# Gated attention and feed-forward block with one-bit and full-precision weights

A Trainium2 kernel in raw Bass, and a series of changes to it. Each change is traced through the code, then its result is given.

The kernel runs 8 tiles of 128 rows through a masked softmax attention, a feed-forward layer with quantised activations and sign weights, a multi-head attention and a second feed-forward layer. Each compute engine has its own program with one loop per phase (`step_a`, `step_b`, `step_c` and the code behind them). Many working buffers have two slots chosen by `p = t % 2`, and the eight PSUM banks `PB[0]` to `PB[7]` are reused from phase to phase. Nothing but semaphores orders the engines: an instruction, or the last of a group of matmuls or transposes, raises a counter on completion, and its consumers wait for a computed count of it.

## The inputs

The reference program's inputs, by name, type and shape:

~~~text
x: float32 [8, 128, 256]
ctx_2048: float32 [8, 128, 256]
mask_BxS2_bk0: bool [8, 128]
mask_BxS2_ik0: int32 [8, 128]
g_xattn: float32 [2]
g_ffn: float32 [2]
L0_ffn_w1: float32 [1024, 256]
L0_ffn_w2: float32 [1024, 256]
L0_ffn_w3: float32 [256, 1024]
L1_xattn_Wq: float32 [256, 256]
L1_xattn_bq: float32 [256]
L1_xattn_Wk: float32 [256, 256]
L1_xattn_bk: float32 [256]
L1_xattn_Wv: float32 [256, 256]
L1_xattn_bv: float32 [256]
L1_xattn_Wo: float32 [256, 256]
L1_xattn_bo: float32 [256]
L1_xattn_ln_gamma: float32 [256]
L1_xattn_ln_beta: float32 [256]
L1_xattn_residual_scale: float32 []
L1_ffn_w_gate: float32 [1024, 256]
L1_ffn_w_up: float32 [1024, 256]
L1_ffn_w_down: float32 [256, 1024]
~~~

## The kernel

This version passes the check below. Parts that the changes do not touch are left out, as marked.

~~~python
import math
from contextlib import ExitStack
import concourse.bass as bass
from concourse import mybir
P = 128
NT = 8
D = 256
DC = D // P
FF = 1024
FC = FF // P
HALF = FF // 2
GS = 64
NH = 16
HD = D // NH
HB32 = 32
CT4 = P // HB32
HPC = P // HD
TG = 512
NG = NT * P // TG
TPG = TG // P
QB = 127.0
Q_EPS = 1e-5
LN_EPS = 1e-5
NEG = 1e30
MAGIC = 1.5 * 2.0 ** 23
CLIP = 50.0
EXP_HI = math.exp(CLIP)
EXP_LO = math.exp(-CLIP)
RES_MAX = 0.3
WARMUPS = 14
KV_PARTS = (("k", 0), ("v", 0), ("k", 1), ("k", 2), ("v", 1), ("k", 3), ("v", 2), ("v", 3))
KV_AT = (1, 2, 2, 3, 4, 5, 6, 7)
SIGN_ORDER = (0, 2, 4, 6, 1, 3, 5, 7)
SIGN_AT = {3: (0, 1, 2), 4: (3, 4), 5: (5, 6), 6: (7, 8), 7: (9, 10, 11)}
ABS_AT = {3: (0, 1), 4: (2, 3), 5: (4,), 6: (5, 6), 7: (7,)}
# ... lines 36 to 39 left out
ALU = mybir.AluOpType
ACT = mybir.ActivationFunctionType
AX = mybir.AxisListType
def live(u):
    return 0 <= u < NT
def need(eng, sem, value):
    if value > 0:
        eng.wait_ge(sem, value)
def pipeline(step, lag=1):
    for t in range(NT + lag):
        step(t, t % 2)
def gated_block(nc, x, ctx, ctx_t, mask_b, mask_i, scalars, w0_in, w3_0, wqkvo, bq, bk, bv, bo,
                gamma, beta, w1_in, wd_1, ident_in, heads_in, out):
    with ExitStack() as stack:
        def sb(name, shape, dt=F32):
            return stack.enter_context(nc.sbuf_tensor(name, shape, dt))
        def sem(name):
            return stack.enter_context(nc.semaphore(name))
        X = sb("X", [P, NT, D])
        CTX = sb("CTX", [P, NT, D])
        CTXT = sb("CTXT", [P, DC, NT * P])
        MASK8 = sb("MASK8", [P, NT, P], U8)
        KTA = sb("KTA", [P, NT, DC, P])
        MASKI = sb("MASKI", [P, NT], I32)
        SC_HI = sb("SC_HI", [P, NT])
        GATES = sb("GATES", [P, 5])
        TANHG = sb("TANHG", [P, 4])
        VG = sb("VG", [P, NT])
        ident = sb("ident", [P, P])
        HM = sb("HM", [P, HPC])
        ONES = sb("ONES", [P, P])
        WARM = sb("WARM", [P, 1])
        MHALF = sb("MHALF", [P, 1])
        WRAW = sb("WRAW", [P, 3, DC * FF])
        SGN = sb("SGN", [P, 3, DC * FF], F32R)
        ABSP = sb("ABSP", [P, NT + 4])
        ABSS = sb("ABSS", [P, 3])
        WSC = sb("WSC", [P, 3])
        WHI = sb("WHI", [P, 3, DC * FF], F32R)
        WLO = sb("WLO", [P, 3, DC * FF], F32R)
        WQK = sb("WQK", [P, 4, DC, D])
        BQ = sb("BQ", [P, DC])
        BK = sb("BK", [P, DC])
        BV = sb("BV", [P, D])
        BO = sb("BO", [P, D])
        GAM = sb("GAM", [P, D])
        BET = sb("BET", [P, D])
        RES = sb("RES", [P, 1])
        ST = sb("ST", [P, 2, 6])
        STA = sb("STA", [P, NT, 6])
        MVS = sb("MVS", [P, NT, 2])
        RSTD = sb("RSTD", [P, NT])
# ... lines 92 to 97 left out
        XH = sb("XH", [P, 2, D])
        HT = sb("HT", [P, 2, DC, P])
        QM = sb("QM", [P, 2, DC, 2, P])
        AB = QM[:].rearrange("p b c e n -> p (b c e) n")
        SM = AB[:, 0:2, :]
        NMX = sb("NMX", [P, 2])
        EX = AB[:, 2:4, :]
        SUM = sb("SUM", [P, 2])
        RC = sb("RC", [P, 1])
        RR = sb("RR", [P, 1])
        ET = AB[:, 4:6, :]
        NMB = sb("NMB", [P, NT])
        NEG1 = sb("NEG1", [P, 1])
        C127 = sb("C127", [P, 1])
        XN = sb("XN", [P, 2, D // GS, GS + 1])
        XSD = sb("XSD", [P, 2, 4])
        XR = sb("XR", [P, 4])
        XRS = sb("XRS", [P, 4])
        XV = sb("XV", [P, D // GS + 1, GS + 1])
        XW = sb("XW", [P, D + GS])
        XQ = sb("XQ", [P, 2, D])
        XQH = sb("XQH", [P, 2, DC, P], F32R)
        XQL = sb("XQL", [P, 2, DC, P], F32R)
        SIL = sb("SIL", [P, 2, HALF])
        HBQ = sb("HBQ", [P, 4, FF])
        HB = sb("HB", [P, 2, FF // GS, GS + 1])
        MASKB = HBQ[:, 0, :].rearrange("p (t n) -> p t n", t=NT)
        HSD = sb("HSD", [P, 2, FF // GS])
        HR = sb("HR", [P, 2, FF // GS])
        HQ = HBQ[:, 2:4, :]
        HQH = sb("HQH", [P, FC, P], F32R)
        HQL = sb("HQL", [P, FC, P], F32R)
        V1 = sb("V1", [P, 2, NH, HB32])
        SEL = sb("SEL", [P, 2 * CT4, HB32])
        SPREAD = sb("SPREAD", [P, 2 * DC, P])
        VA = CTX
        PAR = sb("PAR", [P, 2])
        BQM = sb("BQM", [P, DC, 2])
        PR = HBQ[:].rearrange("p (b a) n -> p b (a n)", b=2)
        RD = sb("RD", [P, P // 2])
        C_OUT = HB[:].rearrange("p b g s -> p (b g s)")[:, 0:6 * D].rearrange("p (k n) -> p k n",
                                                                              k=6)
        OT, DL, XD, PV, D1, D2 = (C_OUT[:, k, :] for k in range(6))
        HTH = SGN[:, 0, :].rearrange("p (c n) -> p c n", c=DC)
        HTL = SGN[:, 1, :].rearrange("p (c n) -> p c n", c=DC)
        GUH = SGN[:, 2, 0:2 * TG].rearrange("p (b n) -> p b n", b=2)
        GUL = SGN[:, 2, 2 * TG:4 * TG].rearrange("p (b n) -> p b n", b=2)
        SG = SIL
        GU = QM[:].rearrange("p b c e n -> p b (c e n)")
        PB = [stack.enter_context(nc.psum_tensor(f"PB{i}", [P, 512], F32)) for i in range(8)]
        def sgn(m, c, a, b):
            return SGN[:, m, c * FF + a:c * FF + b]
        def sgn3(j):
            return SGN[:, 2, j * D:(j + 1) * D]
        def up_down(j):
            return (lambda W: W[:, 0:2, :].rearrange("p m (c n) -> p m c n", c=DC)[
                        :, :, :, j * P:(j + 1) * P],
                    lambda W: W[:, 2, j * D:(j + 1) * D])
        def wcol(W, m, c, j):
            return W[:, m, c * FF + j * P:c * FF + (j + 1) * P]
        def wdown(W, j):
            return W[:, 2, j * D:(j + 1) * D]
        def down_bank(g, k):
            return PB[((4, 7), (5, 6))[g % 2][k // 2]][:, (k % 2) * D:(k % 2 + 1) * D]
        def h_part(p, half):
            g = HALF // GS
            return HB[:, p, half * g:(half + 1) * g, 0:GS]
        def flat(W):
            return W[:].rearrange("p m n -> p (m n)")
        def head_at(h):
            c, j, e = h // HPC, h % HPC // 2, h % 2
            return j * 4 * P + (2 * c + e) * P
# ... lines 170 to 205 left out
        def _(sp):
# ... lines 207 to 232 left out
            sp.wait_ge(w_sgn, NT)
            sp.wait_ge(w_abs1, NT)
            sp.dma_start(WRAW[:, 0:2, :].rearrange("p m (c n) -> p m c n", c=DC),
                         w1_in.rearrange("m c p n -> p m c n")).then_inc(ld["w1"], 16)
# ... lines 237 to 246 left out
        def _(pool):
            nc.gpsimd.memset(MHALF[:], -0.5).then_inc(set_pool, 1)
            nc.gpsimd.memset(ONES[:], 1.0).then_inc(set_pool, 1)
            nc.gpsimd.memset(NEG1[:], -1.0).then_inc(set_pad, 1)
            nc.gpsimd.memset(C127[:], QB).then_inc(set_pad, 1)
            nc.gpsimd.memset(XN[:, :, :, GS:], Q_EPS).then_inc(set_pad, 1)
            nc.gpsimd.memset(HB[:, :, :, GS:], Q_EPS).then_inc(set_pad, 1)
            nc.gpsimd.memset(XV[:, D // GS:, :], 0.0).then_inc(set_pad, 1)
            nc.gpsimd.memset(V1[:], 0.0).then_inc(set_pool, 1)
            nc.gpsimd.memset(SEL[:], 0.0).then_inc(set_pool, 1)
            pool.wait_ge(set_pool, 4)
            for r in range(2 * CT4):
                nc.gpsimd.memset(SEL[:, r, r:r + 1], 1.0).then_inc(set_pool, 1)
            nc.gpsimd.memset(SEL[:, 0, 2 * CT4:], 1.0).then_inc(set_pool, 1)
            def rstd(t, m):
                pool.wait_ge(ve_ready, m + 3)
                nc.gpsimd.tensor_tensor(RSTD[:, bass.ds(t, 1)], MVS[:, bass.ds(t, 1), 1],
                                        MHALF[:], ALU.pow).then_inc(rstd_ready, 1)
            pool.wait_ge(set_pool, 1)
            def half_rstd(half):
                ts = slice(half * NT // 2, (half + 1) * NT // 2)
                pool.wait_ge(ve_ready, half + 1)
                nc.gpsimd.tensor_tensor(RSTD[:, ts], MVS[:, ts, 1],
                                        MHALF[:].broadcast_to([P, NT // 2]), ALU.pow
                                        ).then_inc(rstd_ready, 1)
            def norm_a(t, p):
                pool.wait_ge(xt_done, t - 1)
                pool.wait_ge(ln_done, t)
                pool.wait_ge(rstd_ready, 1 if t < NT // 2 else 2)
                nc.gpsimd.tensor_scalar(XH[:, p, :], X[:, t, :], MVS[:, t, 0:1],
                                        RSTD[:, t:t + 1], ALU.subtract, ALU.mult
                                        ).then_inc(ln_done, 1)
            def x_offset(t):
                nc.gpsimd.tensor_tensor(NMB[:, t:t + 1], MVS[:, t, 0:1], NEG1[:], ALU.mult
                                        ).then_inc(nm_x, 1)
                pool.wait_ge(nm_x, 2 * t + 1)
                pool.wait_ge(rstd_ready, t + 3)
                nc.gpsimd.tensor_tensor(NMB[:, t:t + 1], NMB[:, t:t + 1], RSTD[:, t:t + 1],
                                        ALU.mult).then_inc(nm_x, 1)
# ... lines 286 to 292 left out
            def x_view(buf):
                return buf.rearrange("p (g s) -> p g s", s=GS)
            def x_factor(t):
                pool.wait_ge(b_xd, 5 * t + 2)
                nc.gpsimd.tensor_tensor(XRS[:], XR[:], C127[:].broadcast_to([P, D // GS]),
                                        ALU.mult).then_inc(b_xd, 1)
            def x_scale(t, p):
                x_factor(t)
                pool.wait_ge(b_xd, 5 * t + 3)
                nc.gpsimd.tensor_tensor(XV[:, 0:D // GS, 0:GS], XN[:, p, :, 0:GS],
                                        XRS[:].unsqueeze(2).broadcast_to(x_groups), ALU.mult
                                        ).then_inc(b_xd, 1)
            def x_quantised(t, p):
                pool.wait_ge(b_xd, 5 * t + 5)
                pool.wait_ge(xt_done, NT + t - 1)
                nc.gpsimd.tensor_tensor(x_view(XQ[:, p, :]), x_view(XW[:, 0:D]),
                                        XSD[:, p, :].unsqueeze(2).broadcast_to(x_groups),
                                        ALU.mult).then_inc(b_xq, 1)
            def step_a(t, p):
                if t in (6, 7):
                    x_quantised(t - 6, t - 6)
                if t in (5, 6):
                    x_scale(t - 5, t - 5)
                if t >= 2 and live(t + 2):
                    norm_a(t + 2, p)
                if live(t - 2):
                    rstd(t - 2, t - 2)
                    x_offset(t - 2)
            half_rstd(0)
            norm_a(2, 0)
            norm_a(3, 1)
            half_rstd(1)
            pool.wait_ge(set_pad, 5)
            for t in range(NT + 2):
                step_a(t, t % 2)
            pool.wait_ge(ld["ident"], 16)
            for c in range(DC):
                for half in range(2):
                    spread_rows(c, half)
            def halves(buf, p, half):
                return buf[:, p, half * HALF:(half + 1) * HALF].rearrange("p (g s) -> p g s",
                                                                          s=GS)
            def spread(buf, p, half):
                g = HALF // GS
                return buf[:, p, half * g:(half + 1) * g].unsqueeze(2).broadcast_to([P, g, GS])
            def scale_h(t, p, half):
                pool.wait_ge(b_r, 2 * t + half + 1)
                h = h_part(p, half)
                nc.gpsimd.tensor_tensor(h, h, spread(HR, p, half), ALU.mult).then_inc(b_v, 1)
            def quantised_h(t, p, half):
                need(pool, b_ht, 2 * t - 3 + half)
                pool.wait_ge(b_w, 4 * t + 2 * half + 2)
                nc.gpsimd.tensor_tensor(halves(HQ, p, half), h_part(p, half),
                                        spread(HSD, p, half), ALU.mult).then_inc(b_hq, 1)
            def w_lo_slice(j):
                pool.wait_ge(w_hi, 2 * j + 2)
                for part in up_down(j):
                    nc.gpsimd.tensor_tensor(part(WLO), part(WRAW), part(WHI).bitcast(F32),
                                            ALU.subtract).then_inc(w_lo, 1)
# ... lines 352 to 402 left out
            pool.wait_ge(set_pool, 3)
            pool.wait_ge(c_vo, 4)
            v_tile(0, 0)
            rstd(NT - 2, 2 * NT - 2)
# ... lines 407 to 416 left out
        def _(dve):
            def stats_sum(t, p, m):
                dve.wait_ge(x_done, m + 1)
                nc.vector.bn_stats(ST[:, p, :], X[:, t, :]).then_inc(st_done, 1)
            def stats_mean(t, p, m):
                dve.wait_ge(st_done, m + 1)
                nc.vector.bn_aggr(MVS[:, t, :], ST[:, p, :]).then_inc(mv_ready, 1)
            def stats_eps(t, m):
                dve.wait_ge(mv_ready, m + 1)
                nc.vector.tensor_scalar(MVS[:, t, 1:2], MVS[:, t, 1:2], LN_EPS, None, ALU.add
                                        ).then_inc(ve_ready, 1)
            def stats(t, p, m):
                stats_sum(t, p, m)
                stats_mean(t, p, m)
                stats_eps(t, m)
            def norm(t, p, stage):
                n = t + stage * NT
                need(dve, xt_done, n - 1)
                if stage == 0:
                    dve.wait_ge(rstd_ready, 1)
                else:
                    dve.wait_ge(rstd_ready, n - NT + 3)
                nc.vector.tensor_scalar(XH[:, p, :], X[:, t, :], MVS[:, bass.ds(t, 1), 0],
                                        RSTD[:, bass.ds(t, 1)], ALU.subtract, ALU.mult
                                        ).then_inc(ln_done, 1)
            def stats_half(half):
                ts = range(half * NT // 2, (half + 1) * NT // 2)
                dve.wait_ge(ld[("x", "x2")[half]], 16)
                for t in ts:
                    nc.vector.bn_stats(STA[:, t, :], X[:, t, :]).then_inc(st_in, 1)
                for t in ts:
                    dve.wait_ge(st_in, t + 1)
                    nc.vector.bn_aggr(MVS[:, t, :], STA[:, t, :]).then_inc(mv_in, 1)
                dve.wait_ge(mv_in, ts[-1] + 1)
                th = slice(ts[0], ts[-1] + 1)
                nc.vector.tensor_scalar(MVS[:, th, 1], MVS[:, th, 1], LN_EPS, None, ALU.add
                                        ).then_inc(ve_ready, 1)
            def gate_rows():
                dve.wait_ge(set_dve, 2)
                dve.wait_ge(set_act, 1)
                nc.vector.tensor_scalar(VG[:], VG[:], -0.5, TANHG[:, 0:1], ALU.is_gt, ALU.mult
                                        ).then_inc(set_a, 1)
            stats_half(0)
            dve.wait_ge(ld["mask"], 16)
            nc.vector.tensor_scalar(MASKB, MASK8[:], -1.0, NEG, ALU.add, ALU.mult
                                    ).then_inc(set_dve, 1)
            norm(0, 0, 0)
            norm(1, 1, 0)
            dve.wait_ge(set_dve, 1)
            nc.vector.tensor_reduce(VG[:], MASKB, AX.X, ALU.max).then_inc(set_dve, 1)
            def step_a(t, p):
                if live(t):
                    dve.wait_ge(a_sc, t + 1)
                    need(dve, a_ex, t - 1)
                    nc.vector.scalar_tensor_tensor(
                        out=SM[:, p, :], in0=PB[2 + p][:, 0:P], scalar=1.0 / math.sqrt(D),
                        in1=MASKB[:, t, :], op0=ALU.mult, op1=ALU.add).then_inc(a_mk, 1)
                if live(t - 1):
                    dve.wait_ge(a_ex, t)
# ... lines 476 to 482 left out
                if live(t):
                    dve.wait_ge(a_mk, t + 1)
                    nc.vector.tensor_reduce(NMX[:, p:p + 1], SM[:, p, :], AX.X, ALU.max,
                                            negate=True).then_inc(a_mx, 1)
                if live(t - 1):
                    dve.wait_ge(a_rc, 2 * t)
                    dve.wait_ge(a_ro, t)
                    nc.vector.scalar_tensor_tensor(
                        out=X[:, t - 1, :], in0=PB[7 - p][:, 0:D], scalar=RR[:],
                        in1=X[:, t - 1, :], op0=ALU.mult, op1=ALU.add).then_inc(x_done, 1)
                if live(t - 2):
                    stats_mean(t - 2, p, t - 2)
                if live(t - 1):
                    stats_sum(t - 1, 1 - p, t - 1)
                if live(t - 2):
                    stats_eps(t - 2, t - 2)
                if t == 0:
                    stats_half(1)
                    gate_rows()
                if t - 1 in KV_AT:
                    for n in range(len(KV_PARTS)):
                        if KV_AT[n] == t - 1 and KV_PARTS[n][0] == "v":
# ... lines 505 to 509 left out
                for k in ABS_AT.get(t, ()):
                    nc.vector.tensor_reduce(ABSP[:, k:k + 1], flat(WRAW)[:, k * 512:(k + 1) * 512],
                                            AX.X, ALU.add, apply_absolute_value=True
                                            ).then_inc(w_abs1, 1)
                if t in (5, 6):
                    x_round(t - 5)
                if t in (4, 5):
                    x_absmax(t - 4, t - 4)
                    x_recip(t - 4)
                if t == NT - 1:
                    dve.wait_ge(w_abs1, NT)
                    nc.vector.tensor_reduce(ABSS[:, 0:2],
                                            ABSP[:, 0:NT].rearrange("p (m k) -> p m k", m=2), AX.X,
                                            ALU.add).then_inc(wsum, 1)
                    lo_x(0, 0)
                    dve.wait_ge(wsum, 2)
                    nc.vector.tensor_scalar(WSC[:, 0:2], PB[2][:, 0:2], 1.0 / (D * FF * QB), None,
                                            ALU.mult).then_inc(wsc, 1)
            def v_out(n):
                i = KV_PARTS[n][1]
                dve.wait_ge(c_kv, n + 1)
                nc.vector.tensor_copy(VA[:, 2 * i:2 * i + 2, :],
                                      PB[5][:].rearrange("p (t n) -> p t n", t=2)
                                      ).then_inc(c_vo, 1)
            def x_absmax(t, p):
                dve.wait_ge(xn_done, t + 1)
                need(dve, b_xq, t - 1)
                nc.vector.tensor_reduce(XSD[:, p, :], XN[:, p, :, :], AX.X, ALU.max,
                                        apply_absolute_value=True).then_inc(b_xd, 1)
            def x_recip(t):
                dve.wait_ge(b_xd, 5 * t + 1)
                nc.vector.reciprocal(XR[:], XSD[:, t % 2, :]).then_inc(b_xd, 1)
            def x_round(t):
                dve.wait_ge(b_xd, 5 * t + 4)
                need(dve, b_xq, t)
                nc.vector.tensor_scalar(XW[:], XV[:, :, 0:GS], MAGIC, -MAGIC, ALU.add, ALU.add
                                        ).then_inc(b_xd, 1)
            def lo_x(t, p):
                dve.wait_ge(b_xh, t + 1)
                nc.vector.tensor_tensor(XQL[:, p, :, :].rearrange("p c n -> p (c n)"),
                                        PB[4][:, 0:D],
                                        XQH[:, p, :, :].rearrange("p c n -> p (c n)").bitcast(F32),
                                        ALU.subtract).then_inc(b_xl, 1)
            for t in range(NT + 2):
                step_a(t, t % 2)
            def h_groups(half):
                return slice(half * HALF // GS, (half + 1) * HALF // GS)
            def h_view(buf):
                return buf.rearrange("p (g s) -> p g s", s=GS)
            def h_product(t, p, half):
                n = 2 * t + half
                dve.wait_ge(b_sil, n + 1)
                need(dve, b_hq, n - 3)
                nc.vector.scalar_tensor_tensor(
                    out=h_part(p, half), in0=h_view(PB[2 * half + 1][:]), scalar=WSC[:, 1:2],
                    in1=h_view(SIL[:, half, :]), op0=ALU.mult, op1=ALU.mult).then_inc(b_h, 1)
            def h_absmax(t, p, half):
                dve.wait_ge(b_h, 2 * t + half + 1)
                nc.vector.tensor_reduce(HSD[:, p, h_groups(half)], HB[:, p, h_groups(half), :],
                                        AX.X, ALU.max, apply_absolute_value=True
                                        ).then_inc(b_am, 1)
            def h_recip(t, p, half):
                dve.wait_ge(b_am, 2 * t + half + 1)
                nc.vector.reciprocal(HR[:, p, h_groups(half)], HSD[:, p, h_groups(half)]
                                     ).then_inc(b_r, 1)
            def update_b(u, p):
                dve.wait_ge(b_y, 2 * u + 2)
                nc.vector.scalar_tensor_tensor(
                    out=X[:, u, :], in0=PB[7][:, 0:D], scalar=WSC[:, 2:3], in1=X[:, u, :],
                    op0=ALU.mult, op1=ALU.add).then_inc(x_done, 1)
            def lo_h(u, k):
                dve.wait_ge(b_hh, 2 * u + k + 1)
                js = slice(4 * k, 4 * k + 4)
                nc.vector.tensor_tensor(HQL[:, js, :].rearrange("p c n -> p (c n)"), PB[5 + k][:],
                                        HQH[:, js, :].rearrange("p c n -> p (c n)").bitcast(F32),
                                        ALU.subtract).then_inc(b_hl, 1)
            def down_scale():
                dve.wait_ge(wsum3, 2)
                nc.vector.tensor_scalar(WSC[:, 2:3], PB[7][:, D:D + 1], 1.0 / (D * FF * QB),
                                        TANHG[:, 2:3], ALU.mult, ALU.mult).then_inc(wsc3, 1)
            def step_b(t, p):
                u = t + 2
                if live(u):
                    x_absmax(u, p)
                    x_recip(u)
                h_product(t, p, 0)
                if t == 1:
                    down_scale()
                h_absmax(t, p, 0)
                h_recip(t, p, 0)
                if live(t - 1):
                    lo_h(t - 1, 0)
                if live(t - 2):
                    update_b(t - 2, p)
                if live(t + 1):
# ... lines 605 to 619 left out
                    dve.wait_ge(w_abs, 4)
                    nc.vector.tensor_reduce(ABSS[:, 2:3], ABSP[:, NT:NT + 4], AX.X, ALU.add
                                            ).then_inc(wsum3, 1)
                prepare_c(t)
            def prepare_c(t):
                if t == 3:
                    dve.wait_ge(ld["bias"], 16 * 7)
                    nc.vector.tensor_reduce(PAR[:], HM[:].rearrange("p (j e) -> p e j", e=2), AX.X,
                                            ALU.add).then_inc(set_q, 1)
                    nc.vector.tensor_scalar(SC_HI[:], MASKI[:], 0.5, None, ALU.is_gt
                                            ).then_inc(set_dve, 1)
                    nc.vector.tensor_scalar(RES[:], GATES[:, 4:5], 0.0, RES_MAX, ALU.max, ALU.min
                                            ).then_inc(set_dve, 1)
                if t == 4:
                    dve.wait_ge(set_q, 1)
                    nc.vector.tensor_tensor(BQM[:], BQ[:].unsqueeze(2).broadcast_to([P, DC, 2]),
                                            PAR[:].unsqueeze(1).broadcast_to([P, DC, 2]), ALU.mult
                                            ).then_inc(set_q, 1)
                    dve.wait_ge(set_dve, 4)
                    nc.vector.tensor_scalar(SC_HI[:], SC_HI[:], EXP_HI, EXP_LO, ALU.mult, ALU.max
                                            ).then_inc(set_dve, 1)
                    nc.vector.tensor_scalar(BO[:], BO[:], RES[:], None, ALU.mult
                                            ).then_inc(set_dve, 1)
                if t == 5:
                    nc.vector.tensor_scalar(GAM[:], GAM[:], TANHG[:, 1:2], None, ALU.mult
                                            ).then_inc(set_dve, 1)
                    nc.vector.tensor_scalar(BET[:], BET[:], TANHG[:, 1:2], None, ALU.mult
                                            ).then_inc(set_c, 1)
                if t >= 6:
                    norm(t - 6, t - 6, 2)
            dve.wait_ge(wsc, 1)
            pipeline(step_b, lag=0)
            dve.wait_ge(set_dve, 7)
            lo_h(NT - 1, 0)
            update_b(NT - 2, 0)
# ... lines 655 to 658 left out
            def gu_d(n):
                b = n % 2
                dve.wait_ge(d_sil, n + 1)
                nc.vector.tensor_tensor(GU[:, b, :], SG[:, b, :], PB[2 * b + 1][:], ALU.mult
                                        ).then_inc(d_g, 1)
# ... lines 664 to 682 left out
            def step_c(t, p):
# ... lines 684 to 694 left out
                if live(t - 1):
                    dve.wait_ge(c_sp, t)
                    dve.wait_ge(c_pc, t)
                    nc.vector.tensor_tensor(OT, PV, PB[7][:, D:2 * D], ALU.mult
                                            ).then_inc(c_o, 1)
                if live(t):
                    dve.wait_ge(c_ex, 4 * t + 4)
                    nc.vector.tensor_scalar(PR[:, p, :], PR[:, p, :], SC_HI[:, bass.ds(t, 1)],
                                            EXP_LO, ALU.min, ALU.max).then_inc(c_p, 1)
                if live(t - 3):
                    lo_d(t - 3)
# ... lines 706 to 708 left out
                if live(t - 1):
                    dve.wait_ge(c_dl, t)
                    need(dve, c_d1, t - 1)
                    nc.vector.scalar_tensor_tensor(
                        out=DL, in0=PB[5][:, 0:D], scalar=RES[:], in1=BO[:],
                        op0=ALU.mult, op1=ALU.add).then_inc(c_de, 1)
                    dve.wait_ge(c_de, t)
                    nc.vector.bn_stats(ST2[:], DL).then_inc(c_st, 1)
                    dve.wait_ge(c_st, t)
                    nc.vector.bn_aggr(MV2[:], ST2[:]).then_inc(c_mv, 1)
                    dve.wait_ge(c_mv, t)
                    need(dve, c_of, t - 1)
# ... lines 721 to 730 left out
            def update_d(g):
                for k in range(TPG):
# ... lines 733 to 737 left out
                    nc.vector.scalar_tensor_tensor(
                        out=X[:, t, :], in0=down_bank(g, k), scalar=TANHG[:, 3:4],
                        in1=X[:, t, :], op0=ALU.mult, op1=ALU.add).then_inc(x_done, 1)
            for n in range(2, NG * FC):
                gu_d(n)
# ... lines 743 to 753 left out
        def _(act):
# ... lines 755 to 759 left out
            def warm(func):
                nc.scalar.activation(WARM[:], TANHG[:, 0:1], func).then_inc(set_act, 1)
                warm.count += 1
                act.wait_ge(set_act, warm.count)
            warm.count = 1
            def copy_ht(t, p, bank, ready, used, done, base=0):
                act.wait_ge(ready, t + base + 1)
                need(act, used, t - 1)
                nc.scalar.copy(HT[:, p, :, :].rearrange("p c n -> p (c n)"), PB[bank][:, 0:D]
                               ).then_inc(done, 1)
            def sign_slice(k):
                if k < NT:
                    k = SIGN_ORDER[k]
                s = slice(k * 2 * D, (k + 1) * 2 * D)
                nc.scalar.activation(flat(SGN)[:, s], flat(WRAW)[:, s], ACT.Sign
                                     ).then_inc(w_sgn, 1)
            def abs_w3(k):
                s = slice(k * 2 * D, (k + 1) * 2 * D)
                nc.scalar.activation(WHI[:, 2, s], WRAW[:, 2, s], ACT.Abs,
                                     accum_out=ABSP[:, NT + k:NT + k + 1]).then_inc(w_abs, 1)
            def k_out(n):
                i = KV_PARTS[n][1]
# ... lines 782 to 785 left out
                nc.scalar.activation(KTA[:, 4 * g:4 * g + 4, hc, :],
                                     PB[4][:].rearrange("p (t n) -> p t n", t=4),
                                     ACT.Identity, bias=BK[:, hc:hc + 1]).then_inc(c_ko, 1)
            def norm_x(t, p):
                act.wait_ge(nm_x, 2 * t + 2)
                need(act, b_xd, 5 * (t - 2) + 4)
                nc.scalar.activation(XN[:, p, :, 0:GS],
                                     X[:, t, :].rearrange("p (g s) -> p g s", s=GS), ACT.Identity,
                                     bias=NMB[:, t:t + 1], scale=RSTD[:, t:t + 1]
                                     ).then_inc(xn_done, 1)
            def hi_x(t, p):
                act.wait_ge(xt_done, t + NT + 1)
                need(act, b_gu, 2 * (t - 1))
                nc.scalar.copy(XQH[:, p, :, :].rearrange("p c n -> p (c n)"), PB[4][:, 0:D]
                               ).then_inc(b_xh, 1)
            def step_a(t, p):
                if live(t):
                    act.wait_ge(a_mx, t + 1)
                    need(act, a_te, t - 1)
                    need(act, a_rc, 2 * t - 2)
                    nc.scalar.activation(EX[:, p, :], SM[:, p, :], ACT.Exp,
                                         bias=NMX[:, p:p + 1], accum_out=SUM[:, p:p + 1]
                                         ).then_inc(a_ex, 1)
                    act.wait_ge(a_te, t + 1)
                    need(act, a_ro, t - 1)
                    nc.scalar.copy(ET[:, p, :], PB[2 + p][:, P:2 * P]).then_inc(a_et, 1)
                if live(t + 2):
                    copy_ht(t + 2, p, p, xt_done, a_sc, a_ht)
                if t == NT - 1:
                    hi_x(0, 0)
                if t - 1 in KV_AT:
                    for n in range(len(KV_PARTS)):
                        if KV_AT[n] == t - 1 and KV_PARTS[n][0] == "k":
                            k_out(n)
                if t == 3:
                    act.wait_ge(ld["w0"], 16)
                    act.wait_ge(ld["w0b"], 16)
                if t == 6:
                    act.wait_ge(ld["w3"], 16)
                if 3 <= t <= 5:
                    norm_x(t - 3, (t - 3) % 2)
                for k in SIGN_AT.get(t, ()):
                    sign_slice(k)
            copy_ht(0, 0, 0, xt_done, a_sc, a_ht)
            copy_ht(1, 1, 1, xt_done, a_sc, a_ht)
            act.wait_ge(set_pad, 5)
            for t in range(NT):
                step_a(t, t % 2)
            def hi_slice(j):
                if j == 0:
                    act.wait_ge(ld["w1"], 16)
                    act.wait_ge(ld["wd"], 16)
                for part in up_down(j):
                    nc.scalar.copy(part(WHI), part(WRAW)).then_inc(w_hi, 1)
            def q_out(t):
                act.wait_ge(set_q, 2)
# ... lines 842 to 849 left out
            def silu(t, half):
                act.wait_ge(b_gu, 2 * t + half + 1)
                need(act, b_h, 2 * t + half - 1)
                nc.scalar.activation(SIL[:, half, :], PB[2 * half][:], ACT.Silu,
                                     scale=WSC[:, 0:1]).then_inc(b_sil, 1)
            def round_h(t, p, half):
                h = h_part(p, half)
                act.wait_ge(b_v, 2 * t + half + 1)
                nc.scalar.activation(h, h, ACT.Copy, bias=MAGIC, scale=QB).then_inc(b_w, 1)
                act.wait_ge(b_w, 4 * t + 2 * half + 1)
                nc.scalar.activation(h, h, ACT.Copy, bias=-MAGIC).then_inc(b_w, 1)
            def hi_h(u, k):
                act.wait_ge(b_ht, 2 * u + k + 1)
                need(act, b_y, 2 * u + k - 1)
                nc.scalar.copy(HQH[:, 4 * k:4 * k + 4, :].rearrange("p c n -> p (c n)"),
                               PB[5 + k][:]).then_inc(b_hh, 1)
            def step_b(t, p):
                silu(t, 0)
                if t == 0:
                    abs_w3(0)
                    abs_w3(1)
                if live(t - 1):
                    round_h(t - 1, 1 - p, 1)
                    hi_h(t - 1, 0)
                if live(t + 1):
                    hi_x(t + 1, 1 - p)
                else:
                    copy_ht(0, 0, 4, xt_done, c_q, c_ht, 2 * NT)
                silu(t, 1)
                if t == 0:
                    abs_w3(2)
                    abs_w3(3)
# ... lines 882 to 888 left out
            def hi_d(u):
                act.wait_ge(d_t, u + 1)
                nc.scalar.copy(HTH[:, :, bass.ds(u * P, P)],
                               PB[6][:, D:2 * D].rearrange("p (c n) -> p c n", c=DC)
                               ).then_inc(d_hh, 1)
# ... lines 894 to 898 left out
            def values_out(u):
                act.wait_ge(c_pv, u + 1)
                need(act, c_o, u)
                nc.scalar.copy(PV, PB[6][:, 0:D]).then_inc(c_pc, 1)
            def centred(u):
                act.wait_ge(c_of, u + 1)
                need(act, c_d2, u)
                nc.scalar.activation(D1, DL, ACT.Identity, bias=OFF2[:], scale=RSTD2[:]
                                     ).then_inc(c_d1, 1)
# ... lines 908 to 937 left out
            def silu_d(n):
                b = n % 2
                act.wait_ge(d_gu, n + 1)
                nc.scalar.activation(SG[:, b, :], PB[2 * b][:], ACT.Silu).then_inc(d_sil, 1)
            def hi_gu(n):
                act.wait_ge(d_g, n + 1)
                nc.scalar.copy(GUH[:, n % 2, :], GU[:, n % 2, :]).then_inc(d_gh, 1)
# ... lines 945 to 960 left out
        def _(pe):
# ... lines 962 to 966 left out
            def transpose_x(src, bank, done):
                for c in range(DC):
                    mm = nc.tensor.transpose(PB[bank][:, c * P:(c + 1) * P],
                                             src[:, c * P:(c + 1) * P], ident[:])
                mm.then_inc(done, 1)
            def xt_a(t, p):
                pe.wait_ge(ln_done, t + 1)
                need(pe, a_ht, t - 1)
                transpose_x(XH[:, p, :], p, xt_done)
            def scores_a(t, p):
                pe.wait_ge(a_ht, t + 1)
                need(pe, a_et, t - 1)
                for c in range(DC):
                    mm = nc.tensor.matmul(PB[2 + p][:, 0:P], HT[:, p, c, :],
                                          CTXT[:, c, bass.ds(t * P, P)],
                                          start=(c == 0), stop=(c == DC - 1))
                mm.then_inc(a_sc, 1)
            def transpose_xq(t, p):
                pe.wait_ge(b_xq, t + 1)
                need(pe, b_xl, t)
                transpose_x(XQ[:, p, :], 4, xt_done)
            def step_a(t, p):
                if t + 1 == NT // 2:
                    pe.wait_ge(ld["ctxt2"], 16)
                if live(t + 1):
                    scores_a(t + 1, 1 - p)
                if live(t):
                    pe.wait_ge(a_ex, t + 1)
                    nc.tensor.transpose(PB[2 + p][:, P:2 * P], EX[:, p, :], ident[:]
                                        ).then_inc(a_te, 1)
                if live(t + 2):
                    xt_a(t + 2, p)
                if t == NT - 1:
                    pe.wait_ge(c_ko, 4)
                    transpose_xq(0, 0)
                if live(t):
                    pe.wait_ge(a_et, t + 1)
                    if t == NT // 2:
                        pe.wait_ge(ld["ctx2"], 16)
                    need(pe, x_done, t - 1)
                    nc.tensor.matmul(PB[6 + p][:, 0:D], ET[:, p, :], CTX[:, t, :],
                                     start=True, stop=True).then_inc(a_ro, 1)
                if t == NT - 1:
                    pe.wait_ge(wsum, 1)
                    pe.wait_ge(a_mk, NT - 1)
                    nc.tensor.matmul(PB[2][:, 0:2], ONES[:], ABSS[:, 0:2], start=True, stop=True
                                     ).then_inc(wsum, 1)
                for n in range(len(KV_PARTS)):
                    if KV_AT[n] == t:
                        kv(n)
            def kv(n):
                what, i = KV_PARTS[n]
                if n == 0:
                    pe.wait_ge(ld["kv"], 16)
                if n == 3:
                    pe.wait_ge(ld["ctxt2"], 16)
                if what == "k":
                    need(pe, c_ko, i)
                    hc, g = i % DC, i // DC
                    for c in range(DC):
                        mm = nc.tensor.matmul(PB[4][:], WQK[:, 1, c, hc * P:(hc + 1) * P],
                                              CTXT[:, c, g * 512:(g + 1) * 512],
                                              start=(c == 0), stop=(c == DC - 1))
                else:
                    need(pe, c_vo, i)
                    for k in range(2):
                        for c in range(DC):
                            mm = nc.tensor.matmul(
                                PB[5][:, k * D:(k + 1) * D],
                                CTXT[:, c, (2 * i + k) * P:(2 * i + k + 1) * P],
                                WQK[:, 2, c, :], start=(c == 0), stop=(c == DC - 1))
                mm.then_inc(c_kv, 1)
            xt_a(0, 0)
            xt_a(1, 1)
            pe.wait_ge(ld["ctxt"], 16)
            scores_a(0, 0)
            pe.wait_ge(ld["ctx"], 16)
            for t in range(NT):
                step_a(t, t % 2)
            pe.wait_ge(a_et, NT)
            pe.wait_ge(a_mk, NT)
            pe.wait_ge(ld["qk"], 32)
            def gate_up(t, p, half):
                need(pe, b_h, 2 * t + half - 1)
                if t == 0:
                    pe.wait_ge(w_sgn, 4 * (half + 1))
                a, b = half * HALF, (half + 1) * HALF
                for m in range(2):
                    for c in range(DC):
                        for k, part in enumerate((XQH, XQL)):
                            mm = nc.tensor.matmul(
                                PB[2 * half + m][:], part[:, p, c, :], sgn(m, c, a, b),
                                start=(c == 0 and k == 0), stop=(c == DC - 1 and k == 1))
                mm.then_inc(b_gu, 1)
            def down_b(u, k):
                if u == 0 and k == 0:
# ... lines 1063 to 1083 left out
            def xt_c(t, p):
                pe.wait_ge(ln_done, t + 1 + NT)
                need(pe, c_qm, 4 * t)
                transpose_x(XH[:, p, :], 4, xt_done)
# ... lines 1088 to 1095 left out
            def step_b(t, p):
                pe.wait_ge(b_xl, t + 1)
                gate_up(t, p, 0)
                if t == 0:
                    pe.wait_ge(wsc, 1)
                    pe.wait_ge(c_vo, 4)
                if t == 1:
                    pe.wait_ge(wsum3, 1)
                    nc.tensor.matmul(PB[7][:, D:D + 1], ONES[:], ABSS[:, 2:3], start=True,
                                     stop=True).then_inc(wsum3, 1)
                if live(t - 1):
                    transpose_hq(t - 1, 1 - p, 0)
                if live(t + 1):
                    transpose_xq(t + 1, 1 - p)
                else:
                    pe.wait_ge(b_xl, NT)
                    xt_c(0, 0)
                if live(t - 2):
# ... lines 1114 to 1256 left out
def kernel(**inputs):
# ... lines 1258 to 1262 left out
    args = [nc.dram_tensor(n, a.shape, mybir.dt.from_np(a.dtype), kind="ExternalInput").ap()
            for n, a in arrays.items()]
    out = nc.dram_tensor("out_dram", (NT, P, D), F32, kind="ExternalOutput").ap()
# ... lines 1266 to 1270 left out
    def up(w):
        return w.T.reshape(DC, P, w.shape[0])
    def down(w):
        return w.T.reshape(FC, P, D)
# ... lines 1275 to 1298 left out
~~~

## The check

Each version is built for the chip and then run in the instruction-level simulator with its race detector on. The run must end, and the outputs must be finite and agree with the reference within bounds. A version can fail by a data race (a PSUM bank conflict among them), a semaphore race, a deadlock, NaN or inf, wrong values, a read of memory that it has not written, or a refusal by the build. The simulator fills memory that was never written with NaN and refuses most reads of bytes that still belong to an earlier tile.

## Change 1, to the kernel above

~~~diff
--- before.py
+++ after.py
@@ -516,15 +516,8 @@
                 if t in (4, 5):
                     x_absmax(t - 4, t - 4)
                     x_recip(t - 4)
-                if t == NT - 1:
-                    dve.wait_ge(w_abs1, NT)
-                    nc.vector.tensor_reduce(ABSS[:, 0:2],
-                                            ABSP[:, 0:NT].rearrange("p (m k) -> p m k", m=2), AX.X,
-                                            ALU.add).then_inc(wsum, 1)
+                if t == NT:
                     lo_x(0, 0)
-                    dve.wait_ge(wsum, 2)
-                    nc.vector.tensor_scalar(WSC[:, 0:2], PB[2][:, 0:2], 1.0 / (D * FF * QB), None,
-                                            ALU.mult).then_inc(wsc, 1)
             def v_out(n):
                 i = KV_PARTS[n][1]
                 dve.wait_ge(c_kv, n + 1)
@@ -647,6 +640,12 @@
                                             ).then_inc(set_c, 1)
                 if t >= 6:
                     norm(t - 6, t - 6, 2)
+            dve.wait_ge(w_abs1, NT)
+            nc.vector.tensor_reduce(ABSS[:, 0:2], ABSP[:, 0:NT].rearrange("p (m k) -> p m k", m=2),
+                                    AX.X, ALU.add).then_inc(wsum, 1)
+            dve.wait_ge(wsum, 2)
+            nc.vector.tensor_scalar(WSC[:, 0:2], PB[5][:, 0:2], 1.0 / (D * FF * QB), None, ALU.mult
+                                    ).then_inc(wsc, 1)
             dve.wait_ge(wsc, 1)
             pipeline(step_b, lag=0)
             dve.wait_ge(set_dve, 7)
@@ -793,11 +792,6 @@
                                      X[:, t, :].rearrange("p (g s) -> p g s", s=GS), ACT.Identity,
                                      bias=NMB[:, t:t + 1], scale=RSTD[:, t:t + 1]
                                      ).then_inc(xn_done, 1)
-            def hi_x(t, p):
-                act.wait_ge(xt_done, t + NT + 1)
-                need(act, b_gu, 2 * (t - 1))
-                nc.scalar.copy(XQH[:, p, :, :].rearrange("p c n -> p (c n)"), PB[4][:, 0:D]
-                               ).then_inc(b_xh, 1)
             def step_a(t, p):
                 if live(t):
                     act.wait_ge(a_mx, t + 1)
@@ -811,8 +805,6 @@
                     nc.scalar.copy(ET[:, p, :], PB[2 + p][:, P:2 * P]).then_inc(a_et, 1)
                 if live(t + 2):
                     copy_ht(t + 2, p, p, xt_done, a_sc, a_ht)
-                if t == NT - 1:
-                    hi_x(0, 0)
                 if t - 1 in KV_AT:
                     for n in range(len(KV_PARTS)):
                         if KV_AT[n] == t - 1 and KV_PARTS[n][0] == "k":
@@ -826,11 +818,17 @@
                     norm_x(t - 3, (t - 3) % 2)
                 for k in SIGN_AT.get(t, ()):
                     sign_slice(k)
+            def hi_x(t, p):
+                act.wait_ge(xt_done, t + NT + 1)
+                need(act, b_gu, 2 * (t - 1))
+                nc.scalar.copy(XQH[:, p, :, :].rearrange("p c n -> p (c n)"), PB[4][:, 0:D]
+                               ).then_inc(b_xh, 1)
             copy_ht(0, 0, 0, xt_done, a_sc, a_ht)
             copy_ht(1, 1, 1, xt_done, a_sc, a_ht)
             act.wait_ge(set_pad, 5)
             for t in range(NT):
                 step_a(t, t % 2)
+            hi_x(0, 0)
             def hi_slice(j):
                 if j == 0:
                     act.wait_ge(ld["w1"], 16)
@@ -981,10 +979,6 @@
                                           CTXT[:, c, bass.ds(t * P, P)],
                                           start=(c == 0), stop=(c == DC - 1))
                 mm.then_inc(a_sc, 1)
-            def transpose_xq(t, p):
-                pe.wait_ge(b_xq, t + 1)
-                need(pe, b_xl, t)
-                transpose_x(XQ[:, p, :], 4, xt_done)
             def step_a(t, p):
                 if t + 1 == NT // 2:
                     pe.wait_ge(ld["ctxt2"], 16)
@@ -996,9 +990,6 @@
                                         ).then_inc(a_te, 1)
                 if live(t + 2):
                     xt_a(t + 2, p)
-                if t == NT - 1:
-                    pe.wait_ge(c_ko, 4)
-                    transpose_xq(0, 0)
                 if live(t):
                     pe.wait_ge(a_et, t + 1)
                     if t == NT // 2:
@@ -1006,11 +997,6 @@
                     need(pe, x_done, t - 1)
                     nc.tensor.matmul(PB[6 + p][:, 0:D], ET[:, p, :], CTX[:, t, :],
                                      start=True, stop=True).then_inc(a_ro, 1)
-                if t == NT - 1:
-                    pe.wait_ge(wsum, 1)
-                    pe.wait_ge(a_mk, NT - 1)
-                    nc.tensor.matmul(PB[2][:, 0:2], ONES[:], ABSS[:, 0:2], start=True, stop=True
-                                     ).then_inc(wsum, 1)
                 for n in range(len(KV_PARTS)):
                     if KV_AT[n] == t:
                         kv(n)
@@ -1041,8 +1027,14 @@
             pe.wait_ge(ld["ctxt"], 16)
             scores_a(0, 0)
             pe.wait_ge(ld["ctx"], 16)
+            def transpose_xq(t, p):
+                pe.wait_ge(b_xq, t + 1)
+                need(pe, b_xl, t)
+                transpose_x(XQ[:, p, :], 4, xt_done)
             for t in range(NT):
                 step_a(t, t % 2)
+            pe.wait_ge(c_ko, 4)
+            transpose_xq(0, 0)
             pe.wait_ge(a_et, NT)
             pe.wait_ge(a_mk, NT)
             pe.wait_ge(ld["qk"], 32)
@@ -1097,8 +1089,11 @@
                 pe.wait_ge(b_xl, t + 1)
                 gate_up(t, p, 0)
                 if t == 0:
+                    pe.wait_ge(wsum, 1)
+                    pe.wait_ge(c_vo, 4)
+                    nc.tensor.matmul(PB[5][:, 0:2], ONES[:], ABSS[:, 0:2], start=True, stop=True
+                                     ).then_inc(wsum, 1)
                     pe.wait_ge(wsc, 1)
-                    pe.wait_ge(c_vo, 4)
                 if t == 1:
                     pe.wait_ge(wsum3, 1)
                     nc.tensor.matmul(PB[7][:, D:D + 1], ONES[:], ABSS[:, 2:3], start=True,
~~~

The change moves `transpose_xq(0, 0)`, `hi_x(0, 0)`, `lo_x(0, 0)` and the `ABSS`-to-`WSC` scale computation later, with the scale matmul now writing `PB[5]` inside `step_b`. Two things are to be checked: whether `PB[5][:, 0:2]` is written after the last `v_out` read and read before its next overwrite, and whether the waits on `b_xh`, `b_xl`, `wsum` and `wsc` can all be met in the new order.

Each of the four value parts raises `c_vo` once, with the `v_out` copy that reads `PB[5]`. `step_b` at `t == 0` has `pe.wait_ge(c_vo, 4)` ahead of the matmul into `PB[5][:, 0:2]`, so all four reads are over. The matmul raises `wsum` from 1 to 2, `dve.wait_ge(wsum, 2)` stands before the vector engine's read, and that read raises `wsc`. `pe.wait_ge(wsc, 1)` directly follows the matmul, so every later tensor-engine write comes after the read.

Eight `xt_a` bring `xt_done` to 8, and `transpose_xq(0, 0)` behind the loop brings 9. `hi_x(0, 0)` waits for 9 and raises `b_xh` to 1. `lo_x(0, 0)` at vector step 8 waits for that and raises `b_xl` to 1; `v_out(7)`, earlier in that step, needs `kv(7)`, which the tensor engine issues inside its loop.

The vector engine then leaves its loop and brings `wsum` to 1 with no need of `step_b`. The tensor engine passes `b_xl` 1, runs `gate_up(0, 0, 0)`, finds `wsum` at 1 and brings 2; `wsc` follows. None of these waits depends on work queued behind it.

Verdict: it passes the check.

Result: the version passed the check.

## Change 2, on top of change 1

~~~diff
--- before.py
+++ after.py
@@ -990,6 +990,9 @@
                                         ).then_inc(a_te, 1)
                 if live(t + 2):
                     xt_a(t + 2, p)
+                if t == NT - 1:
+                    pe.wait_ge(c_ko, 4)
+                    transpose_xq(0, 0)
                 if live(t):
                     pe.wait_ge(a_et, t + 1)
                     if t == NT // 2:
~~~

The change adds `pe.wait_ge(c_ko, 4)` and `transpose_xq(0, 0)` to the tensor engine's `step_a` at `t == NT - 1`, with the same pair after the loop kept. Two things are to be checked: whether each wait on `xt_done` still stands for the transpose it is meant for, and whether every write of `PB[4]` by `transpose_xq` is ordered against the reads by `hi_x` and `lo_x`.

`transpose_x` raises `xt_done` once per call. Eight `xt_a` bring 8, the call in `step_a` brings 9, and the call behind the loop brings 10, both for tile 0. `hi_x(0, 0)` waits for 9 and gets the first of them. `hi_x(1, 1)` waits for 1 + 8 + 1 = 10, which the second transpose of tile 0 supplies, so that count no longer stands for tile 1.

Both calls write `PB[4]`. The second waits for `c_ko` at 4 and `b_xq` at 1, both already reached, and `need(pe, b_xl, t)` with `t` 0 emits nothing. Between the two calls the tensor engine waits for `a_et` at 8, `x_done` at 6 and, in `kv(7)`, `c_vo` at 3. None of these follows `hi_x(0, 0)`.

Meanwhile `xt_done` at 9 has released `hi_x(0, 0)` to read `PB[4][:, 0:D]`; `lo_x` comes later, behind `b_xh`. The tensor engine's write and the scalar read share one bank over the same 128 partitions with no order. The Trainium skill's page "PSUM — Partial Sum Buffer" says that the hardware does not arbitrate this, so rewriting identical values does not make it harmless.

Verdict: it fails with a data race.

Result: the version failed with a data race.

~~~text
PsumBankConflict: PSUM bank conflict (core 0): PE WRITE(PB4) and the earlier Activation READ(PB4) both use PSUM bank 4, partitions 0-31, and nothing orders them: the earlier instruction is Activation instruction #48 and engine PE is only synchronized with Activation instructions through #44. Two engines may not access one 2048-byte PSUM bank within the same 32-partition quadrant at the same time, reads included and whether or not their bytes overlap (here partitions 0-127 on Activation and 0-127 on PE): the bank is one single-ported RAM per partition and the hardware does not arbitrate. On trn2 the NEFF runs to completion and NRT reports TRAINIUM_NC_ERROR_TYPE_PSUM_COLLISION (NRT_EXEC_COMPLETED_WITH_ERR, code 1004), a colliding read can return corrupted data and a colliding Activation or DVE write is mostly dropped; measured for every pairing of a PE write, an Activation read or write and a DVE read or write in one block, clean across quadrants and across banks. Order the two with a semaphore wait, or put them on different banks. (neuron-cc's scheduler fences such pairs, in a pass concourse does not run; Tile serializes the accesses to each PSUM bank.)
[cut]
~~~

## Change 3, on top of change 1

This one passes the check and is taken as given; later changes start from it.

~~~diff
--- before.py
+++ after.py
@@ -263,7 +263,7 @@
                 nc.gpsimd.tensor_tensor(RSTD[:, bass.ds(t, 1)], MVS[:, bass.ds(t, 1), 1],
                                         MHALF[:], ALU.pow).then_inc(rstd_ready, 1)
             pool.wait_ge(set_pool, 1)
-            def half_rstd(half):
+            for half in range(2):
                 ts = slice(half * NT // 2, (half + 1) * NT // 2)
                 pool.wait_ge(ve_ready, half + 1)
                 nc.gpsimd.tensor_tensor(RSTD[:, ts], MVS[:, ts, 1],
@@ -271,7 +271,6 @@
                                         ).then_inc(rstd_ready, 1)
             def norm_a(t, p):
                 pool.wait_ge(xt_done, t - 1)
-                pool.wait_ge(ln_done, t)
                 pool.wait_ge(rstd_ready, 1 if t < NT // 2 else 2)
                 nc.gpsimd.tensor_scalar(XH[:, p, :], X[:, t, :], MVS[:, t, 0:1],
                                         RSTD[:, t:t + 1], ALU.subtract, ALU.mult
@@ -309,22 +308,20 @@
                                         XSD[:, p, :].unsqueeze(2).broadcast_to(x_groups),
                                         ALU.mult).then_inc(b_xq, 1)
             def step_a(t, p):
-                if t in (6, 7):
-                    x_quantised(t - 6, t - 6)
-                if t in (5, 6):
-                    x_scale(t - 5, t - 5)
-                if t >= 2 and live(t + 2):
+                if live(t + 2):
                     norm_a(t + 2, p)
                 if live(t - 2):
                     rstd(t - 2, t - 2)
                     x_offset(t - 2)
-            half_rstd(0)
-            norm_a(2, 0)
-            norm_a(3, 1)
-            half_rstd(1)
+                if t == 6:
+                    x_scale(0, 0)
+                if t == 7:
+                    x_quantised(0, 0)
+                    x_scale(1, 1)
             pool.wait_ge(set_pad, 5)
             for t in range(NT + 2):
                 step_a(t, t % 2)
+            x_quantised(1, 1)
             pool.wait_ge(ld["ident"], 16)
             for c in range(DC):
                 for half in range(2):
@@ -439,7 +436,7 @@
                 nc.vector.tensor_scalar(XH[:, p, :], X[:, t, :], MVS[:, bass.ds(t, 1), 0],
                                         RSTD[:, bass.ds(t, 1)], ALU.subtract, ALU.mult
                                         ).then_inc(ln_done, 1)
-            def stats_half(half):
+            for half in range(2):
                 ts = range(half * NT // 2, (half + 1) * NT // 2)
                 dve.wait_ge(ld[("x", "x2")[half]], 16)
                 for t in ts:
@@ -451,19 +448,19 @@
                 th = slice(ts[0], ts[-1] + 1)
                 nc.vector.tensor_scalar(MVS[:, th, 1], MVS[:, th, 1], LN_EPS, None, ALU.add
                                         ).then_inc(ve_ready, 1)
-            def gate_rows():
+                if half == 0:
+                    norm(0, 0, 0)
+                    norm(1, 1, 0)
+                    dve.wait_ge(ld["mask"], 16)
+                    nc.vector.tensor_scalar(MASKB, MASK8[:], -1.0, NEG, ALU.add, ALU.mult
+                                            ).then_inc(set_dve, 1)
+            def valid_gate():
+                dve.wait_ge(set_dve, 1)
+                nc.vector.tensor_reduce(VG[:], MASKB, AX.X, ALU.max).then_inc(set_dve, 1)
                 dve.wait_ge(set_dve, 2)
                 dve.wait_ge(set_act, 1)
                 nc.vector.tensor_scalar(VG[:], VG[:], -0.5, TANHG[:, 0:1], ALU.is_gt, ALU.mult
                                         ).then_inc(set_a, 1)
-            stats_half(0)
-            dve.wait_ge(ld["mask"], 16)
-            nc.vector.tensor_scalar(MASKB, MASK8[:], -1.0, NEG, ALU.add, ALU.mult
-                                    ).then_inc(set_dve, 1)
-            norm(0, 0, 0)
-            norm(1, 1, 0)
-            dve.wait_ge(set_dve, 1)
-            nc.vector.tensor_reduce(VG[:], MASKB, AX.X, ALU.max).then_inc(set_dve, 1)
             def step_a(t, p):
                 if live(t):
                     dve.wait_ge(a_sc, t + 1)
@@ -497,8 +494,7 @@
                 if live(t - 2):
                     stats_eps(t - 2, t - 2)
                 if t == 0:
-                    stats_half(1)
-                    gate_rows()
+                    valid_gate()
                 if t - 1 in KV_AT:
                     for n in range(len(KV_PARTS)):
                         if KV_AT[n] == t - 1 and KV_PARTS[n][0] == "v":
@@ -511,13 +507,14 @@
                     nc.vector.tensor_reduce(ABSP[:, k:k + 1], flat(WRAW)[:, k * 512:(k + 1) * 512],
                                             AX.X, ALU.add, apply_absolute_value=True
                                             ).then_inc(w_abs1, 1)
+                if t in (6, 7):
+                    x_round(t - 6)
                 if t in (5, 6):
-                    x_round(t - 5)
-                if t in (4, 5):
-                    x_absmax(t - 4, t - 4)
-                    x_recip(t - 4)
+                    x_absmax(t - 5, t - 5)
+                    x_recip(t - 5)
                 if t == NT:
                     lo_x(0, 0)
+            dve.wait_ge(set_dve, 1)
             def v_out(n):
                 i = KV_PARTS[n][1]
                 dve.wait_ge(c_kv, n + 1)
@@ -586,8 +583,6 @@
                     x_absmax(u, p)
                     x_recip(u)
                 h_product(t, p, 0)
-                if t == 1:
-                    down_scale()
                 h_absmax(t, p, 0)
                 h_recip(t, p, 0)
                 if live(t - 1):
@@ -613,6 +608,8 @@
                     dve.wait_ge(w_abs, 4)
                     nc.vector.tensor_reduce(ABSS[:, 2:3], ABSP[:, NT:NT + 4], AX.X, ALU.add
                                             ).then_inc(wsum3, 1)
+                if t == 1:
+                    down_scale()
                 prepare_c(t)
             def prepare_c(t):
                 if t == 3:
@@ -814,8 +811,8 @@
                     act.wait_ge(ld["w0b"], 16)
                 if t == 6:
                     act.wait_ge(ld["w3"], 16)
-                if 3 <= t <= 5:
-                    norm_x(t - 3, (t - 3) % 2)
+                if 4 <= t <= 6:
+                    norm_x(t - 4, t % 2)
                 for k in SIGN_AT.get(t, ()):
                     sign_slice(k)
             def hi_x(t, p):
~~~

## Change 4, on top of change 3

~~~diff
--- before.py
+++ after.py
@@ -507,11 +507,11 @@
                     nc.vector.tensor_reduce(ABSP[:, k:k + 1], flat(WRAW)[:, k * 512:(k + 1) * 512],
                                             AX.X, ALU.add, apply_absolute_value=True
                                             ).then_inc(w_abs1, 1)
-                if t in (6, 7):
-                    x_round(t - 6)
                 if t in (5, 6):
                     x_absmax(t - 5, t - 5)
                     x_recip(t - 5)
+                if t in (6, 7):
+                    x_round(t - 6)
                 if t == NT:
                     lo_x(0, 0)
             dve.wait_ge(set_dve, 1)
@@ -583,10 +583,10 @@
                     x_absmax(u, p)
                     x_recip(u)
                 h_product(t, p, 0)
+                if live(t - 1):
+                    lo_h(t - 1, 0)
                 h_absmax(t, p, 0)
                 h_recip(t, p, 0)
-                if live(t - 1):
-                    lo_h(t - 1, 0)
                 if live(t - 2):
                     update_b(t - 2, p)
                 if live(t + 1):
@@ -864,12 +864,13 @@
                     abs_w3(0)
                     abs_w3(1)
                 if live(t - 1):
-                    round_h(t - 1, 1 - p, 1)
                     hi_h(t - 1, 0)
                 if live(t + 1):
                     hi_x(t + 1, 1 - p)
                 else:
                     copy_ht(0, 0, 4, xt_done, c_q, c_ht, 2 * NT)
+                if live(t - 1):
+                    round_h(t - 1, 1 - p, 1)
                 silu(t, 1)
                 if t == 0:
                     abs_w3(2)
~~~

The change issues `x_absmax` and `x_recip` ahead of `x_round` in the vector engine's `step_a`, `lo_h` ahead of `h_absmax`, and `round_h` behind `hi_h` and `hi_x` or `copy_ht`. Two things are to be checked: whether `hi_x`'s wait on `xt_done` can be met before that `round_h` raises `b_w`, and whether each count of `b_xd` awaited is reached by the instructions it is meant to stand for.

`round_h(t - 1, 1 - p, 1)` first runs at `t` 1 of the scalar `step_b`. Ahead of it stands `silu(0, 0)`, which waits for `b_gu` at 1. `gate_up(0, 0, 0)` raises that behind `pe.wait_ge(b_xl, t + 1)`, and `b_xl` 1 comes from `lo_x(0, 0)` at vector step 8. The moved calls of `step_b` are thus reached only after vector step 6, so the second place comes first.

For each tile `b_xd` is to count `x_absmax`, `x_recip`, `x_factor`, the product in `x_scale`, and `x_round`. Vector step 5 brings 1 and 2. Step 6 now issues `x_absmax(1, 1)` first, which waits for `xn_done` at 2 and for nothing on `b_xd`. It can bring 3 while GPSIMD's `x_factor(0)`, released at 2, has not finished. `x_scale(0, 0)` waits for 3 to mean that `XRS` is written, yet tile 1's maximum also meets that wait: a semaphore race, with `XRS` readable too early.

A second fault follows. `x_recip(1)` waits for 6, GPSIMD can bring only 5, and `x_round(0)` is queued behind that wait. The ambiguous wait for 3 is met earlier.

Verdict: it fails with a semaphore race.

Result: the version failed with a semaphore race.

~~~text
SemaphoreRace: Pool (I-165) waits for semaphore $155 b_xd >= 3, which can be met by DVE (I-662) (incremented it to 3) and also by Pool (I-163) (incremented it to 4): on hardware the wait may pass after either.
~~~
